# A change to a kernel

A Trainium2 kernel in raw Bass. Each change is traced through the code before it is run; then its result is given, and at the end why.

## The inputs

From the reference program:

~~~python
kernel_name = 'mk_seq_postln_d1_jaxref_r4_b9217c'
_drawn_inputs = setup_inputs
def setup_inputs(seed: int=0):
    np.random.seed(seed)
    _w = jnp.asarray
    def _L0_attn_setup():
        import jax, jax.numpy as jnp
        import numpy as np
        B, S, D = (2, 512, 1024)
        NH, NKV = (32, 8)
        HD = D // NH
        NREP = NH // NKV
        SCALE = HD ** (-0.5)
        key = jax.random.key(seed)
        kx, kq, kk, kv, ko = jax.random.split(key, 5)
        s = 0.02
        return {'x': jax.random.normal(kx, (B, S, D), dtype=jnp.float32), 'wq': jax.random.normal(kq, (D, NH * HD), dtype=jnp.float32) * s, 'wk': jax.random.normal(kk, (D, NKV * HD), dtype=jnp.float32) * s, 'wv': jax.random.normal(kv, (D, NKV * HD), dtype=jnp.float32) * s, 'wo': jax.random.normal(ko, (NH * HD, D), dtype=jnp.float32) * s}
    _L0_attn_in = _L0_attn_setup()
    def _L0_ffn_setup():
        import jax, jax.numpy as jnp
        import numpy as np
        B, S, IN, OUT = (4, 512, 1024, 1024)
        E, K, R = (8, 2, 16)
        CAP_FACTOR = 3.0
        ALPHA = 1.0 / R
        LN_EPS = 1e-05
        key = jax.random.key(seed)
        ks = jax.random.split(key, 6)
        return {'x': jax.random.normal(ks[0], (B, S, IN), dtype=jnp.float32), 'weight': jax.random.normal(ks[1], (OUT, IN), dtype=jnp.float32) * 0.02, 'lora_A': jax.random.normal(ks[2], (E, IN, R), dtype=jnp.float32) / np.sqrt(R), 'lora_B': jax.random.normal(ks[3], (E, R, OUT), dtype=jnp.float32) * 0.02, 'gw1': jax.random.normal(ks[4], (4 * E, IN), dtype=jnp.float32) * 0.02, 'gb1': jnp.zeros((4 * E,), dtype=jnp.float32), 'ln_gamma': jnp.ones((4 * E,), dtype=jnp.float32), 'ln_beta': jnp.zeros((4 * E,), dtype=jnp.float32), 'gw2': jax.random.normal(ks[5], (E, 4 * E), dtype=jnp.float32) * 0.02, 'gb2': jnp.zeros((E,), dtype=jnp.float32)}
    _L0_ffn_in = _L0_ffn_setup()
    _d = {'L0_attn_x': _L0_attn_in['x'], 'L0_attn_wq': _L0_attn_in['wq'], 'L0_attn_wk': _L0_attn_in['wk'], 'L0_attn_wv': _L0_attn_in['wv'], 'L0_attn_wo': _L0_attn_in['wo'], 'L0_ffn_weight': _L0_ffn_in['weight'], 'L0_ffn_lora_A': _L0_ffn_in['lora_A'], 'L0_ffn_lora_B': _L0_ffn_in['lora_B'], 'L0_ffn_gw1': _L0_ffn_in['gw1'], 'L0_ffn_gb1': _L0_ffn_in['gb1'], 'L0_ffn_ln_gamma': _L0_ffn_in['ln_gamma'], 'L0_ffn_ln_beta': _L0_ffn_in['ln_beta'], 'L0_ffn_gw2': _L0_ffn_in['gw2'], 'L0_ffn_gb2': _L0_ffn_in['gb2']}
    _x0 = _d['L0_attn_x']
    _d['L0_attn_x'] = jax.random.normal(jax.random.fold_in(jax.random.key(seed), 1), (2, 2048, 1024), dtype=_x0.dtype)
    del _x0
    return _d
def setup_inputs(seed=0):
    import zlib
    import numpy as np
    out = dict(_drawn_inputs(seed))
    spreads = {'L0_ffn_gb1': (0.0, 0.8),
     'L0_ffn_ln_gamma': (1.0, 0.6),
     'L0_ffn_ln_beta': (0.0, 0.8),
     'L0_ffn_gb2': (0.0, 0.369)}
    factors = {'L0_attn_wq': 5.303,
     'L0_attn_wk': 5.276,
     'L0_ffn_lora_A': 3.626,
     'L0_ffn_lora_B': 3.624,
     'L0_ffn_gw1': 4.077,
     'L0_ffn_gw2': 4.125}
    for name, (base, spread) in spreads.items():
        noise = np.random.default_rng([zlib.crc32(name.encode()), seed]).standard_normal(out[name].shape)
        drawn = base * np.exp(spread * noise) if base else spread * noise
        out[name] = jnp.asarray(drawn.astype(out[name].dtype))
    for name, factor in factors.items():
        out[name] = (out[name] * factor).astype(out[name].dtype)
    return out
~~~

## The kernel

This version passes the check below. Parts that the changes do not touch are left out, as marked.

~~~python
import concourse.bass as bass
from concourse import mybir
from collections import namedtuple
from contextlib import ExitStack
import numpy as np
F32 = mybir.dt.float32
F32R = mybir.dt.float32r
BF16 = mybir.dt.bfloat16
I32 = mybir.dt.int32
U32 = mybir.dt.uint32
ALU = mybir.AluOpType
ACT = mybir.ActivationFunctionType
AX = mybir.AxisListType
P = 128
BANK = 512
B, S, D = 2, 2048, 1024
N = B * S
NH, NKV, HD = 32, 8, 32
REP = NH // NKV
KC = D // P
SCALE = HD ** -0.5
NEG = -1e30
E, R, TOPK = 8, 16, 2
GH = 4 * E
CAPACITY = int(3.0 * N / E)
LN_EPS = 1e-5
def make_identity(pool, ident, sem):
    pool.memset(ident[:, :], 0.0).then_inc(sem, 1)
    pool.wait_ge(sem, 1)
    pool.affine_select(out=ident[:, :], in_=ident[:, :], compare_op=ALU.not_equal, fill=1.0,
                       base=0, pattern=[[-1, P]], channel_multiplier=1).then_inc(sem, 1)
def matmul3(pe, out, lhs_hi, lhs_lo, rhs_hi, rhs_lo, first, last):
# ... lines 33 to 39 stand in the diff
    KV = NKV * HD
    WC = D + 2 * KV
    QG, KG, VG = D // P, KV // P, SUB
    G = QG + KG + VG
    GB = 7
    WB = 3
    T_AT = 4
    assert G % GB == 0 and G % 2 == 0
# ... lines 48 to 62 stand in the diff
        w_lo_done = sem("p1_w_lo_done")
        x_in = [sem(f"p1_x_in{k}") for k in range(KC)]
        xT_hi_done = sem("p1_xT_hi_done")
        xT_lo_done = sem("p1_xT_lo_done")
        group_done = sem("p1_group_done")
        out_hi_done = sem("p1_out_hi_done")
        evacuated = sem("p1_evacuated")
        stored = [sem(f"p1_stored{i}") for i in range(2)]
        HALF = (QG + KG) // 2 * 32 + VG // 2 * 16
# ... lines 72 to 80 stand in the diff
                if k >= WB:
                    sp.wait_ge(w_lo_done, k - WB + 1)
                rows = slice(k * P, (k + 1) * P)
# ... lines 84 to 90 stand in the diff
                    if g < QG + KG:
                        hi, lo, r = (q_hi, q_lo, g) if g < QG else (k_hi, k_lo, g - QG)
                        rows = slice(r * P, (r + 1) * P)
                        sp.dma_start(hi[rows, cols], out_hi[:, g % 2, :].bitcast(F32)).then_inc(stored[g % 2], 16)
                        sp.dma_start(lo[rows, cols], out_lo[:, g % 2, :].bitcast(F32)).then_inc(stored[g % 2], 16)
                    else:
                        s = g - QG - KG
                        sp.dma_start(v_d[:, :, bass.ds(t * SUB + s, 1), :].rearrange("g p t d -> p g (t d)"),
                                     v_out[:, g % 2, :].rearrange("p (g d) -> p g d", d=HD)
                                     ).then_inc(stored[g % 2], 16)
# ... lines 101 to 106 stand in the diff
            for k in range(KC):
                sp.wait_ge(xT_lo_done, k + 1)
                load_x(1, k)
            tile(0)
            with sp.Fori(0, NT // 2 - 2) as i:
                tile(2 * i + 1)
# ... lines 113 to 123 stand in the diff
                    cols = slice(g * P, (g + 1) * P)
                    return matmul3(pe, bank[:, :], w_hi[:, k, cols], w_lo[:, k, cols],
                                   xh[:, k, :], xl[:, k, :], k == 0, k == KC - 1)
# ... lines 127 to 139 stand in the diff
                for g in range(GB):
                    done = product(0, g, k)
                    if k == KC - 1:
                        done.then_inc(group_done, 1)
            tile(0, 0, begin=GB)
# ... lines 145 to 153 stand in the diff
            def tile(t, par, last=False):
                for g in range(G):
                    if g < QG + KG:
                        act.wait_ge(stored[g % 2], stored_before(t, g))
                        act.wait_ge(group_done, t * G + g + 1)
                        act.activation(out_hi[:, g % 2, :], acc[g % GB][:, :], ACT.Copy).then_inc(out_hi_done, 1)
                    if T_AT <= g < T_AT + KC and not last:
                        split_x(t + 1, 1 - par, g - T_AT)
            for k in range(KC):
                split_x(0, 0, k)
                act.wait_ge(w_in[k % WB], 48 * (k // WB + 1))
                act.activation(w_hi[:, k, :], w_raw[:, k % WB, :], ACT.Copy).then_inc(w_hi_done, 1)
            tile(0, 0)
            with act.Fori(0, NT // 2 - 1) as i:
# ... lines 168 to 175 stand in the diff
                                  ALU.subtract).then_inc(xT_lo_done, 1)
            def tile(t, par, last=False):
                for g in range(G):
                    bank = acc[g % GB]
                    if g < QG + KG:
                        dve.wait_ge(out_hi_done, t * (QG + KG) + g + 1)
                        dve.tensor_tensor(out_lo[:, g % 2, :], bank[:, :], out_hi[:, g % 2, :].bitcast(F32),
                                          ALU.subtract).then_inc(evacuated, 1)
                    else:
                        dve.wait_ge(stored[g % 2], stored_before(t, g))
                        dve.wait_ge(group_done, t * G + g + 1)
# ... lines 187 to 192 stand in the diff
                dve.tensor_tensor(w_lo[:, k, :], w_raw[:, k % WB, :], w_hi[:, k, :].bitcast(F32),
                                  ALU.subtract).then_inc(w_lo_done, 1)
            tile(0, 0)
            with dve.Fori(0, NT // 2 - 1) as i:
# ... lines 197 to 207 stand in the diff
            self.den0 = until_split.enter_context(nc.sbuf_tensor("p3_den0", [P, S // 4], F32))
        self.a_lo0 = sb("p3_a_lo0", [P, KC, P], F32R)
        with ExitStack() as until_last_chunks:
            tmp = lambda name, shape, dt=F32: until_last_chunks.enter_context(nc.sbuf_tensor(name, shape, dt))
            self.q_st0 = tmp("p2_q_st0", [P, S // BANK, REP, BANK], F32R)
            self.k_st0 = tmp("p2_k_st0", [P, S], F32R)
            self.v0 = tmp("p2_v0", [P, S // P, HD])
            self.q_st1 = tmp("p2_q_st1", [P, S // BANK, REP, BANK], F32R)
        with ExitStack() as after_wo:
            tmp = lambda name, shape, dt=F32: after_wo.enter_context(nc.sbuf_tensor(name, shape, dt))
# ... lines 218 to 251 left out
    def vector(self, dve):
        def split_wo(n):
            dve.wait_ge(self.wo_in[n], 16)
            dve.tensor_copy(self.wo_hi[:, n, :], self.wo_raw[n][:, :]).then_inc(self.wo_hi_done, 1)
            dve.wait_ge(self.wo_hi_done, n + 1)
            dve.tensor_tensor(self.wo_lo[:, n, :], self.wo_raw[n][:, :], self.wo_hi[:, n, :].bitcast(F32), ALU.subtract
                              ).then_inc(self.wo_lo_done, 1)
        dve.wait_ge(self.den_in[0], 64)
        dve.reciprocal(self.den0[:, :], self.den0[:, :]).then_inc(self.rec_done[0], 1)
        for n in range(4):
            split_wo(n)
        dve.wait_ge(self.a_in, 16 * (1 + REP))
        dve.tensor_tensor(self.a_raw[:, :, :], self.a_raw[:, :, :], self.recip[:, :, :], ALU.mult).then_inc(self.a_done, 1)
        for n in range(4, KC):
            split_wo(n)
        dve.wait_ge(self.a_done, 1)
        dve.tensor_copy(self.a_hi0[:, :, :], self.a_raw[:, :, :]).then_inc(self.a_hi_done, 1)
# ... lines 269 to 275 stand in the diff
    CK = 512
    NK = S // CK
    SUB = CK // P
    NT = S // P
    ROWS = 3 * HD
    STEPS = [(c, t) for c in range(NC) for t in range(2 * c + 2)]
    NS = len(STEPS)
# ... lines 283 to 292 left out
    PB = 22
# ... lines 294 to 316 left out
    ITEMS = []
# ... lines 318 to 320 left out
    NI = len(ITEMS)
    def item_heads(i):
        return SUB // key_tiles(*(ITEMS[i][k] for k in (1, 3, 4)))
    def item_keys(i):
        return P * key_tiles(*(ITEMS[i][k] for k in (1, 3, 4)))
    def item_width(i):
        return CK if ITEMS[i][0] == "maxrow" else item_heads(i) * item_keys(i)
    def items_read(i):
        return sum(item[0] == "score" for item in ITEMS[:i + 1])
# ... lines 330 to 336 stand in the diff
            for i in range(i0, i1):
                out[s0 + (i - i0) * (s1 - s0) // (i1 - i0)].append((i // NI, i % NI))
        return out
    STEADY = place([(0, AHEAD), (NS, NI + AHEAD)])
    OPENING = place([(0, FIRST_AHEAD)] + [(FIRST_STEP[2 * c] - 2, ROW_AT[c] + 1) for c in range(1, NK)]
                    + [(NS, NI + AHEAD)])
    CLOSING = [[(ahead, i) for ahead, i in items if not ahead] for items in STEADY]
    QM = 3
    bank_of = lambda i: i % QM
    bank_user = lambda i: i - QM if i >= QM else max(x for x in range(NI) if x % QM == i) - NI
# ... lines 347 to 350 left out
    def at_least(engine, semaphore, value):
        if value > 0:
            engine.wait_ge(semaphore, value)
    ctx = ExitStack()
    with ctx:
# ... lines 356 to 380 stand in the diff
        m_in = [[sem(f"p2_m_in{i}_{c}") for c in range(NK)] for i in range(2)]
        item_done = sem("p2_item_done")
        item_read = sem("p2_item_read")
        neg_done = sem("p2_neg_done")
        max_done = sem("p2_max_done")
        scored = sem("p2_scored")
        exp_done = sem("p2_exp_done")
        slot_done = sem("p2_slot_done")
        added = sem("p2_added")
# ... lines 390 to 392 left out
        def over(engine):
            engine.wait_ge(slot_done, NG * NSL)
            engine.wait_ge(chunk_done, (NG - 1) * NCHUNK + LAST_SUMS.chunks[NC])
            engine.wait_ge(o_read, NG * NC)
            for i in range(2):
                engine.wait_ge(o_stored[i], 16 * NG * NC)
        def banks_read(pe):
# ... lines 400 to 426 stand in the diff
                sp.dma_start(aT_d[bass.ds(g * P, P), cols], o_raw[c % 2][:, 0:CQ]).then_inc(o_stored[c % 2], 16)
                sp.dma_start(den_d[bass.ds(g * REP, REP), cols], o_raw[c % 2][0:P:HD, CQ:2 * CQ]
                             ).then_inc(o_stored[c % 2], 16)
            def group(n, par, placed, load=True, more=True, last=False):
                b, g = batch_head(n)
                b1, g1 = batch_head(n + 1)
                b2, g2 = batch_head(n + 2)
# ... lines 434 to 455 left out
                for _, what, c in sorted(events):
# ... lines 457 to 462 left out
                    elif what == "reciprocals":
                        opening.send_reciprocals(sp)
                    elif what == "load wo":
                        if c > 1:
                            sp.wait_ge(scored, n * NS + FIRST_STEP[2 * (c // 2)])
                        opening.load_wo(sp, c)
                    elif what == "next rows":
# ... lines 470 to 500 stand in the diff
            group(NG - 2, 0, STEADY, load=False)
# ... lines 502 to 507 stand in the diff
            pool.memset(mask_k[:, :], 0.0).then_inc(ident_done, 1)
            pool.wait_ge(ident_done, 4)
            pool.tensor_copy(ident_bf[:, :], ident[:, :]).then_inc(consts_done, 1)
            pool.affine_select(out=mask_q[:, :], in_=mask_q[:, :], compare_op=ALU.is_ge, fill=NEG,
# ... lines 512 to 517 stand in the diff
                    for t in range(1, plan.pooled[c]):
                        s = FIRST_STEP[c] + t
                        pool.wait_ge(exp_done, n * NS + s + 1)
                        if t == 1:
                            at_least(pool, chunk_done, n * NCHUNK + max(0, plan.chunks[c] - 1))
# ... lines 523 to 527 left out
                                               ALU.add).then_inc(added, 1)
            group(0, SUMS)
# ... lines 530 to 564 stand in the diff
                if t == 0 and c % 2 == 0:
                    pe.wait_ge(m_in[par][c // 2], q_loads(n, par) // 3)
                keys, q0, pair = k_st[par][0:ROWS + 1, t * P:(t + 1) * P], (c % 2) * CQ, km[s % 2]
                if t >= 2 * c:
                    first = t - 2 * c
                    for x in range(1, first - 1, -1):
                        four = pair[:, x, :].rearrange("p (h q) -> p h q", h=REP)
                        last = pe.matmul(four, keys, q_st[par][0:ROWS + 1, c // 2, :, q0 + x * P:q0 + (x + 1) * P],
                                         start=True, stop=x > first)
                    last = pe.matmul(four, ident_bf[:, :], mask_k[:, :].unsqueeze(1).to_broadcast([P, REP, P]),
                                     start=False, stop=True)
                else:
                    for x in range(2):
                        two = pair[:, x, :].rearrange("p (h q) -> p h q", h=2)
                        last = pe.matmul(two, keys, q_st[par][0:ROWS + 1, c // 2, 2 * x:2 * x + 2, q0:q0 + CQ],
# ... lines 580 to 586 left out
            def values(n, par, sl, plan):
                c, steps = SLOTS[sl]
                if sl == 0:
                    pe.wait_ge(v_in[par], q_loads(n, par) // 3)
                pe.wait_ge(exp_done, n * NS + steps[-1] + 1)
                if steps[0] == FIRST_STEP[c]:
                    at_least(pe, o_read, n * NC + c)
                for s in steps:
                    t = STEPS[s][1]
                    last = weighted(v[par][:, t, :], probs[(n * NS + s) % PB], 0, offset(s), t == 0)
                    if not plan.on_pool(s):
                        last = weighted(ones[:, :], probs[(n * NS + s) % PB], CQ, offset(s), False)
                last.then_inc(slot_done, 1)
                if t == 2 * c + 1 and plan.pooled[c]:
                    pe.wait_ge(added, n * NADD + plan.adds_before[c + 1])
                    weighted(ones[:, :], psums[c % 2], CQ, 0, False).then_inc(chunk_done, 1)
            def group(n, par, placed, plan=SUMS):
                for sl, (_, steps) in enumerate(SLOTS):
# ... lines 605 to 623 stand in the diff
            values(NG - 1, 1, NSL - 1, LAST_SUMS)
        def scalar(act):
# ... lines 626 to 632 left out
            def negate(m, i):
                c = ITEMS[i][1]
                act.wait_ge(item_done, m * NI + i + 1)
                act.activation(neg_max[c][:, :], qm[bank_of(i)][0:REP * SUB, 0:P], ACT.Copy, scale=-1.0
                               ).then_inc(neg_done, 1)
# ... lines 638 to 667 left out
                    elif started:
                        output(n - 1, NC - 1, SUMS)
# ... lines 670 to 705 stand in the diff
        self.engine, self.semaphore, self.held, self.base, self.n = engine, semaphore, held, 0, 0
    def start(self, base):
        self.base, self.n = base, 0
    def link(self, instruction):
        self.n += 1
        instruction.then_inc(self.semaphore, 1)
        self.engine.wait_ge(self.semaphore, self.base + self.n)
    def hold(self):
        self.engine.sem_inc(self.held, 1)
def feed_forward(nc, sem, opening, over, banks_read, x, aT_d, wT, ag, lora_B, gw2T_in, rows_in, den_d, rec_d, y_d, yTh_d, yTl_d, low_d, out):
    ER = E * R
    AG = ER + GH
    NT = N // P
    HALF = D // 2
    ROWS = 3 * GH + E
    x_t = x.rearrange("b (t p) d -> (b t) p d", p=P)
    out_t = out.rearrange("b (t p) d -> (b t) p d", p=P)
    y_t = y_d.rearrange("(t p) d -> t p d", p=P)
    ctx = ExitStack()
# ... lines 725 to 731 stand in the diff
        experts_i = sb("p3_experts_i", [P, E], I32)
        ag_w = sb("p3_ag_w", [P, KC, 2 * AG], F32R)
# ... lines 734 to 740 stand in the diff
        a_hi = [opening.a_hi0, sb("p3_a_hi1", [P, KC, P], F32R)]
        a_lo = [opening.a_lo0, sb("p3_a_lo1", [P, KC, P], F32R)]
# ... lines 743 to 776 left out
        YB, TB = 4, 3
# ... lines 778 to 793 left out
        ident_done, pool_const = sem("p3_ident_done"), sem("p3_pool_const")
# ... lines 795 to 828 left out
        REC_AT = 7
# ... lines 830 to 1310 left out
def build(nc, xT, wT, ag, gw2T, rows, x, wq, wk, wv, wo, lora_B, out):
    dram = lambda name, shape: nc.dram_tensor(name, shape, F32, kind="Internal").ap()
    q_hi, q_lo = dram("q_hi", [D, N]), dram("q_lo", [D, N])
    k_hi, k_lo = dram("k_hi", [NKV * HD, N]), dram("k_lo", [NKV * HD, N])
    v_d = dram("v", [NKV, P, N // P, HD])
    aT_d = dram("attended_T", [D, N])
    den_d, rec_d = dram("denominators", [NH, N]), dram("reciprocals", [NH, N])
    y_d = dram("y", [N, D])
    yTh_d, yTl_d = dram("yT_hi", [N // P, P, KC, P]), dram("yT_lo", [N // P, P, KC, P])
# ... lines 1320 to 1333 stand in the diff
        def _(pool):
            attention.gpsimd(pool)
# ... lines 1336 to 1349 stand in the diff
_OUT = ((B, S, D), "float32")
def kernel(**inputs):
    import numpy as _np
    import concourse.bacc as _bacc
    from concourse.bass_utils import run_bass_kernel_spmd as _run
    given = {name: _np.asarray(a) for name, a in inputs.items()}
# ... lines 1356 to 1363 left out
    laid.update((name, given[name]) for name in _INS)
    nc = _bacc.Bacc("TRN2", target_bir_lowering=False, num_devices=1)
    arrays, args = {}, []
    for name, a in laid.items():
        a = _np.ascontiguousarray(a)
        arrays[f"in_{name}"] = a
        args.append(nc.dram_tensor(f"in_{name}", a.shape, mybir.dt.from_np(a.dtype), kind="ExternalInput").ap())
    args.append(nc.dram_tensor("out", _OUT[0], mybir.dt.from_np(_np.dtype(_OUT[1])), kind="ExternalOutput").ap())
    build(nc, *args)
    return _run(nc, [arrays], core_ids=[0]).results[0]["out"]
~~~

## The check

Each version is built for the chip and then run in the instruction-level simulator with its race detector on. The run must end, and the outputs must be finite and agree with the reference within bounds. A version can fail by a data race, a semaphore race, a deadlock, NaN or inf, wrong values, a read of memory that it has not written, or a refusal by the build. The simulator fills memory that was never written with NaN and refuses most reads of bytes that still belong to an earlier tile. The race detector takes semaphore waits and drains, with what follows from them, as order. Queue order serves between TensorE's matmuls and transposes, except in the row-tile case below; on another engine it does not order a compute instruction's write after an earlier compute instruction's read, whatever the distance. It also counts as data races, when nothing orders them, two engines on one PSUM bank and 32-partition quadrant, reads included; two matmuls from different row tiles of one tiling mode into one bank and quadrant; and two Pool instructions in which different Q7 cores both read or both write the same 16 partitions, the cores being counted from each operand's start partition. A wait on an engine's compute instruction covers its earlier compute instructions. Most reads of SBUF or PSUM bytes last written under another tensor's name are refused, padding included.

## Change 1, to the kernel above

~~~diff
--- before.py
+++ after.py
@@ -33,7 +33,11 @@
     pe.matmul(out, lhs_hi, rhs_hi, start=first, stop=False)
     pe.matmul(out, lhs_hi, rhs_lo, start=False, stop=False)
     return pe.matmul(out, lhs_lo, rhs_hi, start=False, stop=last)
-def project_qkv(nc, sem, xT, wq, wk, wv, q_hi, q_lo, k_hi, k_lo, v_d):
+Programs = namedtuple("Programs", "sync gpsimd tensor scalar vector")
+Projected = namedtuple("Projected", "weights_split last_tile first_batch_stored all_stored products_done banks_free")
+class Ahead:
+    sync = tensor = vector = None
+def project_qkv(nc, sem, ahead, xT, wq, wk, wv, q_hi, q_lo, k_hi, k_lo, v_d):
     TT = 512
     NT = N // TT
     SUB = TT // P
@@ -48,15 +52,16 @@
     ctx = ExitStack()
     with ctx:
         sb = lambda name, shape, dt: ctx.enter_context(nc.sbuf_tensor(name, shape, dt))
-        w_hi = sb("p1_w_hi", [P, KC, WC], F32R)
-        w_lo = sb("p1_w_lo", [P, KC, WC], F32R)
         w_raw = sb("p1_w_raw", [P, WB, WC], F32)
         x_raw = sb("p1_x_raw", [P, KC, TT], F32)
-        xT_hi = [sb(f"p1_xT_hi{i}", [P, KC, TT], F32R) for i in range(2)]
-        xT_lo = [sb(f"p1_xT_lo{i}", [P, KC, TT], F32R) for i in range(2)]
+        xT_hi, xT_lo = [sb("p1_xT_hi0", [P, KC, TT], F32R)], [sb("p1_xT_lo0", [P, KC, TT], F32R)]
         out_hi = sb("p1_out_hi", [P, 2, TT], F32R)
         out_lo = sb("p1_out_lo", [P, 2, TT], F32R)
         v_out = sb("p1_v_out", [P, 2, KV], F32)
+        xT_hi.append(sb("p1_xT_hi1", [P, KC, TT], F32R))
+        xT_lo.append(sb("p1_xT_lo1", [P, KC, TT], F32R))
+        w_hi = sb("p1_w_hi", [P, KC, WC], F32R)
+        w_lo = sb("p1_w_lo", [P, KC, WC], F32R)
         acc = [ctx.enter_context(nc.psum_tensor(f"p1_acc{i}", [P, BANK], F32)) for i in range(GB)]
         w_in = [sem(f"p1_w_in{i}") for i in range(WB)]
         w_hi_done = sem("p1_w_hi_done")
@@ -72,9 +77,22 @@
         def stored_before(t, g):
             n = g // 2
             return t * HALF + min(n, (QG + KG) // 2) * 32 + max(0, n - (QG + KG) // 2) * 16
-        block = ctx.enter_context(nc.Block())
-        @block.sync
-        def _(sp):
+        def weights_split(engine):
+            engine.wait_ge(w_lo_done, KC)
+        def last_tile(engine):
+            engine.wait_ge(xT_lo_done, NT * KC)
+            engine.wait_ge(group_done, (NT - 1) * G)
+        def first_batch_stored(engine):
+            for i in range(2):
+                engine.wait_ge(stored[i], NT // B * HALF)
+        def all_stored(engine):
+            for i in range(2):
+                engine.wait_ge(stored[i], NT * HALF)
+        def products_done(engine):
+            engine.wait_ge(group_done, NT * G)
+        def banks_free(engine, groups):
+            engine.wait_ge(evacuated, (NT - 1) * G + groups)
+        def sync(sp):
             def load_x(t, k):
                 sp.dma_start(x_raw[:, k, :], xT[k * P:(k + 1) * P, bass.ds(t * TT, TT)]).then_inc(x_in[k], 16)
             def load_w(k):
@@ -84,7 +102,7 @@
                 sp.dma_start(w_raw[:, k % WB, 0:D], wq[rows, :]).then_inc(w_in[k % WB], 16)
                 sp.dma_start(w_raw[:, k % WB, D:D + KV], wk[rows, :]).then_inc(w_in[k % WB], 16)
                 sp.dma_start(w_raw[:, k % WB, D + KV:WC], wv[rows, :]).then_inc(w_in[k % WB], 16)
-            def tile(t, load=True):
+            def tile(t, load=True, last=False):
                 for g in range(G):
                     sp.wait_ge(evacuated, t * G + g + 1)
                     cols = bass.ds(t * TT, TT)
@@ -101,6 +119,8 @@
                     if T_AT < g <= T_AT + KC and load:
                         sp.wait_ge(xT_lo_done, (t + 1) * KC + g - T_AT)
                         load_x(t + 2, g - T_AT - 1)
+                    if last:
+                        ahead.sync(sp, g)
             for k in range(KC):
                 load_x(0, k)
                 load_w(k)
@@ -113,11 +133,8 @@
                 tile(2 * i + 2)
             tile(NT - 3)
             tile(NT - 2, load=False)
-            tile(NT - 1, load=False)
-            for i in range(2):
-                sp.wait_ge(stored[i], NT * HALF)
-        @block.tensor
-        def _(pe):
+            tile(NT - 1, load=False, last=True)
+        def tensor(pe):
             def product(par, g, k):
                 xh, xl, bank = xT_hi[par], xT_lo[par], acc[g % GB]
                 if g < QG + KG:
@@ -127,13 +144,15 @@
                 rows = slice((g - QG - KG) * P, (g - QG - KG + 1) * P)
                 return matmul3(pe, bank[:, 0:KV], xh[:, k, rows], xl[:, k, rows],
                                w_hi[:, k, D + KV:WC], w_lo[:, k, D + KV:WC], k == 0, k == KC - 1)
-            def tile(t, par, begin=0):
+            def tile(t, par, begin=0, last=False):
                 pe.wait_ge(xT_lo_done, (t + 1) * KC)
                 for g in range(begin, G):
                     pe.wait_ge(evacuated, t * G + g + 1 - GB)
                     for k in range(KC):
                         done = product(par, g, k)
                     done.then_inc(group_done, 1)
+                    if last:
+                        ahead.tensor(pe, g)
             for k in range(KC):
                 pe.wait_ge(w_lo_done, k + 1)
                 pe.wait_ge(xT_lo_done, k + 1)
@@ -145,9 +164,8 @@
             with pe.Fori(0, NT // 2 - 1) as i:
                 tile(2 * i + 1, 1)
                 tile(2 * i + 2, 0)
-            tile(NT - 1, 1)
-        @block.scalar
-        def _(act):
+            tile(NT - 1, 1, last=True)
+        def scalar(act):
             def split_x(t, par, k):
                 act.wait_ge(x_in[k], 16 * t + 16)
                 act.activation(xT_hi[par][:, k, :], x_raw[:, k, :], ACT.Copy).then_inc(xT_hi_done, 1)
@@ -168,8 +186,7 @@
                 tile(2 * i + 1, 1)
                 tile(2 * i + 2, 0)
             tile(NT - 1, 1, last=True)
-        @block.vector
-        def _(dve):
+        def vector(dve):
             def split_x(t, par, k):
                 dve.wait_ge(xT_hi_done, t * KC + k + 1)
                 dve.tensor_tensor(xT_lo[par][:, k, :], x_raw[:, k, :], xT_hi[par][:, k, :].bitcast(F32),
@@ -187,6 +204,8 @@
                         dve.tensor_copy(v_out[:, g % 2, :], bank[:, 0:KV]).then_inc(evacuated, 1)
                     if T_AT <= g < T_AT + KC and not last:
                         split_x(t + 1, 1 - par, g - T_AT)
+                    if last:
+                        ahead.vector(dve, g)
             for k in range(KC):
                 split_x(0, 0, k)
                 dve.wait_ge(w_hi_done, k + 1)
@@ -197,11 +216,22 @@
                 tile(2 * i + 1, 1)
                 tile(2 * i + 2, 0)
             tile(NT - 1, 1, last=True)
-Programs = namedtuple("Programs", "sync gpsimd tensor scalar vector")
+        return (Programs(sync, None, tensor, scalar, vector),
+                Projected(weights_split, last_tile, first_batch_stored, all_stored, products_done, banks_free))
 class Opening:
     def __init__(self, nc, sem, ctx, wo, aT_d, den_d, rec_d):
         self.wo, self.aT_d, self.den_d, self.rec_d = wo, aT_d, den_d, rec_d
         sb = lambda name, shape, dt=F32: ctx.enter_context(nc.sbuf_tensor(name, shape, dt))
+        with ExitStack() as until_over:
+            tmp = lambda name, shape, dt=F32: until_over.enter_context(nc.sbuf_tensor(name, shape, dt))
+            NK, SUB = S // BANK, BANK // P
+            self.part_max = [tmp(f"p2_part_max{c}", [P, REP, SUB, c + 1]) for c in range(NK)]
+            self.row_max = [tmp(f"p2_row_max{c}", [P, REP * SUB]) for c in range(NK)]
+            self.neg_max = [tmp(f"p2_neg_max{c}", [REP * SUB, P], F32R) for c in range(NK)]
+            self.ident = tmp("p2_ident", [P, P])
+            self.ident_bf, self.mask_q, self.mask_k = (tmp(f"p2_{n}", [P, P], BF16) for n in ("ident_bf", "mask_q", "mask_k"))
+            self.ones = tmp("p2_ones", [P, HD])
+        self.x_sb0, self.p3_ident = sb("p3_x0", [P, D]), sb("p3_ident", [P, P])
         self.a_raw, self.recip = sb("p3_a_raw", [P, KC, P]), sb("p3_recip", [P, KC, P])
         self.a_hi0 = sb("p3_a_hi0", [P, KC, P], F32R)
         with ExitStack() as until_split:
@@ -269,7 +299,7 @@
         dve.wait_ge(self.a_hi_done, 1)
         dve.tensor_tensor(self.a_lo0[:, :, :], self.a_raw[:, :, :], self.a_hi0[:, :, :].bitcast(F32), ALU.subtract
                           ).then_inc(self.a_lo_done, 1)
-def attend(nc, sem, opening, q_hi, q_lo, k_hi, k_lo, v_d, aT_d, den_d):
+def attend(nc, sem, opening, ahead, projected, q_hi, q_lo, k_hi, k_lo, v_d, aT_d, den_d):
     NG = B * NKV
     CQ = 256
     NC = S // CQ
@@ -330,7 +360,9 @@
     NR = items_read(NI - 1)
     AHEAD = NI // 2
     ROW_AT = [ITEMS.index(("maxrow", c)) for c in range(NK)]
-    FIRST_AHEAD = ROW_AT[0] + 1
+    BETWEEN = {9: 2, 10: 5, 11: 5, 12: 4, 13: 4}
+    FIRST_AHEAD = sum(BETWEEN.values())
+    assert ROW_AT[0] == FIRST_AHEAD - BETWEEN[13] - 1 and FIRST_AHEAD < ROW_AT[1]
     def place(marks):
         out = [[] for _ in range(NS)]
         for (s0, i0), (s1, i1) in zip(marks, marks[1:]):
@@ -356,25 +388,21 @@
         sb = lambda name, shape, dt: ctx.enter_context(nc.sbuf_tensor(name, shape, dt))
         ps = lambda name, shape: ctx.enter_context(nc.psum_tensor(name, shape, F32))
         rest_of_q = sb("p2_rest_of_q", [P, S // P * HD + BANK * REP], F32)
-        ident = sb("p2_ident", [P, P], F32)
-        ident_bf = sb("p2_ident_bf", [P, P], BF16)
-        mask_q = sb("p2_mask_q", [P, P], BF16)
-        mask_k = sb("p2_mask_k", [P, P], BF16)
-        ones = sb("p2_ones", [P, HD], F32)
+        ident, ident_bf, mask_q, mask_k, ones = (opening.ident, opening.ident_bf, opening.mask_q, opening.mask_k,
+                                                 opening.ones)
+        part_max, row_max, neg_max = opening.part_max, opening.row_max, opening.neg_max
         q_st = [opening.q_st0, opening.q_st1]
         k_st = [opening.k_st0, sb("p2_k_st1", [P, S], F32R)]
         v = [opening.v0, sb("p2_v1", [P, NT, HD], F32)]
         probs = [sb(f"p2_probs{i}", [P, REP, CQ], F32) for i in range(PB)]
         psums = [sb(f"p2_psums{i}", [P, REP, CQ], F32) for i in range(2)]
-        part_max = [sb(f"p2_part_max{c}", [P, REP, SUB, c + 1], F32) for c in range(NK)]
-        row_max = [sb(f"p2_row_max{c}", [P, REP * SUB], F32) for c in range(NK)]
-        neg_max = [sb(f"p2_neg_max{c}", [REP * SUB, P], F32R) for c in range(NK)]
         o_raw = [sb(f"p2_o_raw{i}", [P, 2 * CQ], F32) for i in range(2)]
         qm = [ps(f"p2_qm{i}", [P, BANK]) for i in range(QM)]
         km = [ps(f"p2_km{i}", [P, 2, BANK]) for i in range(2)]
         o_ps = ps("p2_o", [P, BANK])
         ident_done = sem("p2_ident_done")
         consts_done = sem("p2_consts_done")
+        ones_done = sem("p2_ones_done")
         q_in = [[sem(f"p2_q_in{i}_{c}") for c in range(NK)] for i in range(2)]
         k_in = [[sem(f"p2_k_in{i}_{c}") for c in range(NK)] for i in range(2)]
         v_in = [sem(f"p2_v_in{i}") for i in range(2)]
@@ -400,27 +428,38 @@
             pe.wait_ge(item_read, NG * NR)
             pe.wait_ge(neg_done, NG * NK)
             pe.wait_ge(o_read, NG * NC)
+        def load_q(sp, b, g, par, c):
+            rows, cols = bass.ds(g * P, P), bass.ds(b * S + c * CK, CK)
+            for at, src in ((0, q_hi), (HD, q_lo), (2 * HD, q_hi)):
+                sp.dma_start(q_st[par][at:at + HD, c, :, :].bitcast(F32),
+                             src[rows, cols].rearrange("(h d) t -> d h t", d=HD)).then_inc(q_in[par][c], 16)
+        def load_k(sp, b, g, par, c):
+            rows, cols = bass.ds(g * HD, HD), bass.ds(b * S + c * CK, CK)
+            for at, src in ((0, k_hi), (HD, k_hi), (2 * HD, k_lo)):
+                sp.dma_start(k_st[par][at:at + HD, c * CK:(c + 1) * CK].bitcast(F32), src[rows, cols]
+                             ).then_inc(k_in[par][c], 16)
+        def load_v(sp, b, g, par):
+            sp.dma_start(v[par][:, :, :],
+                         v_d[bass.ds(g, 1), :, bass.ds(b * NT, NT), :].rearrange("g p t d -> (g p) t d")
+                         ).then_inc(v_in[par], 16)
+        def send_max(sp, m, par, c):
+            sp.wait_ge(neg_done, m * NK + c + 1)
+            sp.dma_start(q_st[par][ROWS:ROWS + 1, c, :, :].bitcast(F32),
+                         neg_max[c][:, :].bitcast(F32)).then_inc(m_in[par][c], 16)
+        def loads_ahead(sp, g):
+            if g == 1:
+                projected.last_tile(sp)
+                projected.first_batch_stored(sp)
+            if 1 <= g <= NK:
+                load_k(sp, 0, 0, 0, g - 1)
+                load_q(sp, 0, 0, 0, g - 1)
+            if g == NK + 1:
+                load_v(sp, 0, 0, 0)
+            if g == 12:
+                send_max(sp, 0, 0, 0)
         def sync(sp):
             def batch_head(n):
                 return n // NKV % B, n % NKV
-            def load_q(b, g, par, c):
-                rows, cols = bass.ds(g * P, P), bass.ds(b * S + c * CK, CK)
-                for at, src in ((0, q_hi), (HD, q_lo), (2 * HD, q_hi)):
-                    sp.dma_start(q_st[par][at:at + HD, c, :, :].bitcast(F32),
-                                 src[rows, cols].rearrange("(h d) t -> d h t", d=HD)).then_inc(q_in[par][c], 16)
-            def load_k(b, g, par, c):
-                rows, cols = bass.ds(g * HD, HD), bass.ds(b * S + c * CK, CK)
-                for at, src in ((0, k_hi), (HD, k_hi), (2 * HD, k_lo)):
-                    sp.dma_start(k_st[par][at:at + HD, c * CK:(c + 1) * CK].bitcast(F32), src[rows, cols]
-                                 ).then_inc(k_in[par][c], 16)
-            def load_v(b, g, par):
-                sp.dma_start(v[par][:, :, :],
-                             v_d[bass.ds(g, 1), :, bass.ds(b * NT, NT), :].rearrange("g p t d -> (g p) t d")
-                             ).then_inc(v_in[par], 16)
-            def send_max(m, par, c):
-                sp.wait_ge(neg_done, m * NK + c + 1)
-                sp.dma_start(q_st[par][ROWS:ROWS + 1, c, :, :].bitcast(F32),
-                             neg_max[c][:, :].bitcast(F32)).then_inc(m_in[par][c], 16)
             def store_o(n, b, g, c):
                 sp.wait_ge(o_read, n * NC + c + 1)
                 cols = bass.ds(b * S + c * CQ, CQ)
@@ -470,31 +509,27 @@
                         opening.load_next_rows(sp)
                     elif what == "load q":
                         sp.wait_ge(scored, n * NS + FIRST_STEP[2 * c + 2])
-                        load_q(b2, g2, par, c)
+                        load_q(sp, b2, g2, par, c)
                     elif what == "load k":
                         sp.wait_ge(scored, n * NS + FIRST_STEP[NC - 1] + SUB * (c + 1))
-                        load_k(b2, g2, par, c)
+                        load_k(sp, b2, g2, par, c)
                     elif what == "load v":
                         sp.wait_ge(slot_done, n * NSL)
-                        load_v(b1, g1, 1 - par)
+                        load_v(sp, b1, g1, 1 - par)
                     elif what == "store o":
                         store_o(n, b, g, c)
                     elif what == "store o before":
                         store_o(n - 1, *before, c)
                     elif what == "max":
-                        send_max(n, par, c)
+                        send_max(sp, n, par, c)
                     else:
-                        send_max(n + 1, 1 - par, c)
+                        send_max(sp, n + 1, 1 - par, c)
+            projected.products_done(sp)
+            projected.all_stored(sp)
             for c in range(NK):
-                load_k(0, 0, 0, c)
-                load_q(0, 0, 0, c)
-                if c == 1:
-                    load_v(0, 0, 0)
-                    send_max(0, 0, 0)
-            for c in range(NK):
-                load_k(0, 1, 1, c)
-                load_q(0, 1, 1, c)
-            load_v(0, 1, 1)
+                load_k(sp, 0, 1, 1, c)
+                load_q(sp, 0, 1, 1, c)
+            load_v(sp, 0, 1, 1)
             group(0, 0, OPENING)
             for n in range(1, NG - 2):
                 group(n, n % 2, STEADY)
@@ -502,6 +537,7 @@
             group(NG - 1, 1, CLOSING, load=False, more=False, last=True)
             store_o(NG - 1, B - 1, NKV - 1, NC - 1)
         def gpsimd(pool):
+            projected.weights_split(pool)
             make_identity(pool, ident, ident_done)
             pool.memset(ones[:, :], 1.0).then_inc(consts_done, 1)
             pool.memset(mask_q[:, :], 0.0).then_inc(ident_done, 1)
@@ -512,6 +548,14 @@
                                base=0, pattern=[[-1, P]], channel_multiplier=1).then_inc(consts_done, 1)
             pool.affine_select(out=mask_k[:, :], in_=mask_k[:, :], compare_op=ALU.is_ge, fill=NEG,
                                base=0, pattern=[[1, P]], channel_multiplier=-1).then_inc(consts_done, 1)
+            pool.wait_ge(consts_done, 4)
+            for i in range(2):
+                if i == 0:
+                    projected.last_tile(pool)
+                else:
+                    pool.wait_ge(ones_done, 1)
+                    projected.products_done(pool)
+                pool.memset(k_st[i][ROWS:ROWS + 1, :].bitcast(F32), 1.0).then_inc(ones_done, 1)
             def group(n, plan):
                 for c in range(NC):
                     sums = psums[c % 2]
@@ -530,35 +574,46 @@
             for n in range(1, NG - 1):
                 group(n, SUMS)
             group(NG - 1, LAST_SUMS)
+        def score_item(pe, m, par, i):
+            user = bank_user(i)
+            if ITEMS[user][0] == "maxrow":
+                at_least(pe, neg_done, (m if user >= 0 else m - 1) * NK + ITEMS[user][1] + 1)
+            else:
+                at_least(pe, item_read, (m if user >= 0 else m - 1) * NR + items_read(user % NI))
+            bank = qm[bank_of(i)]
+            if ITEMS[i][0] == "maxrow":
+                c = ITEMS[i][1]
+                pe.wait_ge(max_done, m * NK + c + 1)
+                pe.transpose(bank[0:REP * SUB, 0:P], row_max[c][:, :], ident[:, :]).then_inc(item_done, 1)
+                return
+            _, c, h, sub, j = ITEMS[i]
+            if (h, sub, j) == (0, 0, 0):
+                pe.wait_ge(q_in[par][c], q_loads(m, par))
+                pe.wait_ge(k_in[par][c], q_loads(m, par))
+            keys = item_keys(i)
+            heads = item_heads(i)
+            for x in range(heads):
+                last = pe.matmul(bank[:, x * keys:(x + 1) * keys], q_st[par][0:ROWS, c, h + x, sub * P:(sub + 1) * P],
+                                 k_st[par][0:ROWS, j * CK:j * CK + keys], start=x == 0, stop=j < c)
+            if j == c:
+                diagonal = bank[:, 0:heads * keys].rearrange("p (h k) -> p h k", h=heads)[:, :, keys - P:keys]
+                last = pe.matmul(diagonal, ident_bf[:, :], mask_q[:, :].unsqueeze(1).to_broadcast([P, heads, P]),
+                                 start=False, stop=True)
+            last.then_inc(item_done, 1)
+        def q_loads(m, par):
+            return 24 * (m - par) + 48
+        def items_ahead(pe, g):
+            if g not in BETWEEN:
+                return
+            first = sum(n for at, n in BETWEEN.items() if at < g)
+            if first == 0:
+                pe.wait_ge(ident_done, 2)
+                pe.wait_ge(consts_done, 4)
+            for i in range(first, first + BETWEEN[g]):
+                if i < QM:
+                    projected.banks_free(pe, 8 + i)
+                score_item(pe, 0, 0, i)
         def tensor(pe):
-            def item(m, par, i):
-                user = bank_user(i)
-                if ITEMS[user][0] == "maxrow":
-                    at_least(pe, neg_done, (m if user >= 0 else m - 1) * NK + ITEMS[user][1] + 1)
-                else:
-                    at_least(pe, item_read, (m if user >= 0 else m - 1) * NR + items_read(user % NI))
-                bank = qm[bank_of(i)]
-                if ITEMS[i][0] == "maxrow":
-                    c = ITEMS[i][1]
-                    pe.wait_ge(max_done, m * NK + c + 1)
-                    pe.transpose(bank[0:REP * SUB, 0:P], row_max[c][:, :], ident[:, :]).then_inc(item_done, 1)
-                    return
-                _, c, h, sub, j = ITEMS[i]
-                if (h, sub, j) == (0, 0, 0):
-                    pe.wait_ge(q_in[par][c], q_loads(m, par))
-                    pe.wait_ge(k_in[par][c], q_loads(m, par))
-                keys = item_keys(i)
-                heads = item_heads(i)
-                for x in range(heads):
-                    last = pe.matmul(bank[:, x * keys:(x + 1) * keys], q_st[par][0:ROWS, c, h + x, sub * P:(sub + 1) * P],
-                                     k_st[par][0:ROWS, j * CK:j * CK + keys], start=x == 0, stop=j < c)
-                if j == c:
-                    diagonal = bank[:, 0:heads * keys].rearrange("p (h k) -> p h k", h=heads)[:, :, keys - P:keys]
-                    last = pe.matmul(diagonal, ident_bf[:, :], mask_q[:, :].unsqueeze(1).to_broadcast([P, heads, P]),
-                                     start=False, stop=True)
-                last.then_inc(item_done, 1)
-            def q_loads(m, par):
-                return 24 * (m - par) + 48
             def scores(n, par, s):
                 c, t = STEPS[s]
                 at_least(pe, exp_done, n * NS + s - 1)
@@ -605,19 +660,18 @@
                     for s in steps:
                         leading = 1 if s == steps[0] else 0
                         for ahead, i in placed[s][:leading]:
-                            item(n + ahead, (par + ahead) % 2, i)
+                            score_item(pe, n + ahead, (par + ahead) % 2, i)
                         scores(n, par, s)
                         for ahead, i in placed[s][leading:]:
-                            item(n + ahead, (par + ahead) % 2, i)
+                            score_item(pe, n + ahead, (par + ahead) % 2, i)
                     if sl > 0:
                         values(n, par, sl - 1, plan)
                     elif n > 0:
                         values(n - 1, 1 - par, NSL - 1, SUMS)
-            pe.wait_ge(ident_done, 2)
-            pe.wait_ge(consts_done, 6)
-            for i in range(FIRST_AHEAD):
-                item(0, 0, i)
+            projected.banks_free(pe, 14)
+            pe.wait_ge(ones_done, 1)
             group(0, 0, OPENING)
+            pe.wait_ge(ones_done, 2)
             for n in range(1, NG - 1):
                 group(n, n % 2, STEADY)
             group(NG - 1, 1, CLOSING, LAST_SUMS)
@@ -670,36 +724,39 @@
             for i in range(FIRST_AHEAD):
                 if ITEMS[i][0] == "maxrow":
                     negate(0, i)
+            projected.products_done(act)
             group(0, OPENING)
             for n in range(1, NG - 1):
                 group(n, STEADY)
             group(NG - 1, CLOSING, LAST_SUMS)
             output(NG - 1, NC - 1, LAST_SUMS)
+        def max_item(dve, m, i):
+            if ITEMS[i][0] == "maxrow":
+                return
+            _, c, h, sub, j = ITEMS[i]
+            heads = item_heads(i)
+            dve.wait_ge(item_done, m * NI + i + 1)
+            dve.reduce_max(part_max[c][:, h:h + heads, sub, j], qm[bank_of(i)][:, 0:item_width(i)].rearrange(
+                "p (h k) -> p h k", h=heads), AX.X).then_inc(item_read, 1)
+            if (h + heads, sub, j) == (REP, SUB - 1, c):
+                dve.wait_ge(item_read, m * NR + items_read(i))
+                dve.reduce_max(row_max[c][:, :], part_max[c][:, :, :, :].rearrange("p h s j -> p (h s) j"), AX.X).then_inc(max_done, 1)
+        def maxima_ahead(dve, g):
+            if g in BETWEEN:
+                first = sum(n for at, n in BETWEEN.items() if at < g)
+                for i in range(first, first + BETWEEN[g]):
+                    max_item(dve, 0, i)
         def vector(dve):
-            def item(m, i):
-                if ITEMS[i][0] == "maxrow":
-                    return
-                _, c, h, sub, j = ITEMS[i]
-                heads = item_heads(i)
-                dve.wait_ge(item_done, m * NI + i + 1)
-                dve.reduce_max(part_max[c][:, h:h + heads, sub, j], qm[bank_of(i)][:, 0:item_width(i)].rearrange(
-                    "p (h k) -> p h k", h=heads), AX.X).then_inc(item_read, 1)
-                if (h + heads, sub, j) == (REP, SUB - 1, c):
-                    dve.wait_ge(item_read, m * NR + items_read(i))
-                    dve.reduce_max(row_max[c][:, :], part_max[c][:, :, :, :].rearrange("p h s j -> p (h s) j"), AX.X).then_inc(max_done, 1)
             def group(n, placed):
                 for items in placed:
                     for ahead, i in items:
-                        item(n + ahead, i)
-            for i in range(2):
-                dve.memset(k_st[i][ROWS:ROWS + 1, :].bitcast(F32), 1.0).then_inc(consts_done, 1)
-            for i in range(FIRST_AHEAD):
-                item(0, i)
+                        max_item(dve, n + ahead, i)
             group(0, OPENING)
             for n in range(1, NG - 1):
                 group(n, STEADY)
             group(NG - 1, CLOSING)
             opening.vector(dve)
+        ahead.sync, ahead.tensor, ahead.vector = loads_ahead, items_ahead, maxima_ahead
         return Programs(sync, gpsimd, tensor, scalar, vector), over, banks_read
 class Chain:
     def __init__(self, engine, semaphore, held):
@@ -725,7 +782,7 @@
     with ctx:
         sb = lambda name, shape, dt=F32: ctx.enter_context(nc.sbuf_tensor(name, shape, dt))
         ps = lambda name, shape: ctx.enter_context(nc.psum_tensor(name, shape, F32))
-        ident = sb("p3_ident", [P, P])
+        ident = opening.p3_ident
         ones = sb("p3_ones", [P, P])
         eps = sb("p3_eps", [P, 1])
         experts = sb("p3_experts", [P, E])
@@ -734,7 +791,7 @@
         gw2T = sb("p3_gw2T", [GH, E])
         rows = sb("p3_rows", [P, ROWS])
         wm_raw = sb("p3_wm_raw", [P, D])
-        x_sb = [sb(f"p3_x{i}", [P, D]) for i in range(2)]
+        x_sb = [opening.x_sb0, sb("p3_x1", [P, D])]
         y = [sb(f"p3_y{i}", [P, D]) for i in range(2)]
         a_raw = opening.a_raw
         recip = opening.recip
@@ -1320,14 +1377,17 @@
     low_d = dram("low", [N // P, P, E * R])
     with ExitStack() as ctx:
         sem = lambda name: ctx.enter_context(nc.semaphore(name))
-        project_qkv(nc, sem, xT, wq, wk, wv, q_hi, q_lo, k_hi, k_lo, v_d)
+        ahead = Ahead()
+        projection, projected = project_qkv(nc, sem, ahead, xT, wq, wk, wv, q_hi, q_lo, k_hi, k_lo, v_d)
         opening = Opening(nc, sem, ctx, wo, aT_d, den_d, rec_d)
-        attention, over, banks_read = attend(nc, sem, opening, q_hi, q_lo, k_hi, k_lo, v_d, aT_d, den_d)
+        attention, over, banks_read = attend(nc, sem, opening, ahead, projected, q_hi, q_lo, k_hi, k_lo, v_d,
+                                               aT_d, den_d)
         mixing = feed_forward(nc, sem, opening, over, banks_read, x, aT_d, wT, ag, lora_B, gw2T, rows, den_d, rec_d,
                               y_d, yTh_d, yTl_d, low_d, out)
         block = ctx.enter_context(nc.Block())
         @block.sync
         def _(sp):
+            projection.sync(sp)
             attention.sync(sp)
             mixing.sync(sp)
         @block.gpsimd
@@ -1336,14 +1396,17 @@
             mixing.gpsimd(pool)
         @block.tensor
         def _(pe):
+            projection.tensor(pe)
             attention.tensor(pe)
             mixing.tensor(pe)
         @block.scalar
         def _(act):
+            projection.scalar(act)
             attention.scalar(act)
             mixing.scalar(act)
         @block.vector
         def _(dve):
+            projection.vector(dve)
             attention.vector(dve)
             mixing.vector(dve)
 _INS = ["L0_attn_x", "L0_attn_wq", "L0_attn_wk", "L0_attn_wv", "L0_attn_wo", "L0_ffn_lora_B"]
~~~

### Trace

1. The hunks in order.
- `Projected` and `Ahead` are added, `Programs` moves up, and `project_qkv` takes `ahead`.
- Phase-1 SBUF order becomes w_raw, x_raw, xT_hi0, xT_lo0, out_hi, out_lo, v_out, xT_hi1, xT_lo1, w_hi, w_lo.
- The phase-1 `nc.Block()` goes. Six wait helpers use `w_lo_done`, `xT_lo_done`, `group_done`, `stored` and `evacuated`.
- SP, PE and DVE call the `ahead` hooks in the last tile. The final `stored` wait moves.
- `Opening` gains a freed scope `until_over` (part_max, row_max, neg_max, ident, masks, ones), then `x_sb0` and `p3_ident`.
- `FIRST_AHEAD` becomes 20. `ones_done` is new.
- Group-0 loads move to `loads_ahead`. Group-1 loads wait on `products_done` and `all_stored`.
- Pool waits on `weights_split` and takes over the `k_st` ones row.
- `score_item` and `max_item` are hoisted. PE waits on `banks_free(14)` and `ones_done`; ACT waits on `products_done`.
- All phases share one block.

2. Counts. NT = 8, G = 8+2+4 = 14, HALF = 5·32+2·16 = 192. `evacuated` ends at 112, which is `banks_free(pe, 14)` = 98+14. `consts_done` loses the two DVE memsets, so 6 becomes 4: ones, ident_bf and two masks. Pool's `ident_done` 4 is unchanged.

3. Phase-1 layout per partition in KiB, taking allocation as a stack (inferred from the reordering; the Trainium skill does not say). w_raw 0–18, x_raw 18–34, xT_hi0 34–50, xT_lo0 50–66, out_hi 66–70, out_lo 70–74, v_out 74–76, xT_hi1 76–92, xT_lo1 92–108, w_hi 108–156, w_lo 156–204. The total equals the old one.

4. `until_over` in bytes: part_max 64+128+192+256 = 640, row_max 256, neg_max 4·512 = 2048, ident 512, three bf16 tiles 768, ones 128, total 4352. It lies inside w_raw. The last readers of w_raw are ACT's copy (`w_hi_done`) and DVE's subtract, which waits on `w_hi_done`. Pool's `weights_split` waits for `w_lo_done` ≥ 8 before `make_identity`, which covers both. DVE writes part_max after `item_done`, and PE reached that point after `consts_done` 4, so the order carries through Pool. ACT's neg_max follows `item_done` in the same way.

5. After the scope closes, `x_sb0` (0–4096) and `p3_ident` (4096–4608) alias it and cover 4352 bytes plus some padding; a_raw starts at 4608. Is x_sb0 loaded before attention ends? The two tensors were formerly feed-forward allocations over attention's region, gated by `over`. The feed-forward lines are left out. The old ident, masks and max tiles sat in that same region, so no new kind of aliasing is printed.

6. Opening offsets in KiB: a_raw 4.5–8.5, recip to 12.5, a_hi0 to 16.5, den0 and a_lo0 16.5–20.5, q_st0 20.5–52.5, k_st0 52.5–60.5, v0 60.5–62.5, q_st1 62.5–94.5. q_st0, k_st0 and v0 overlay x_raw, xT_hi0 and xT_lo0 only, since 62.5 < 66. `last_tile` waits for `xT_lo_done` ≥ 64, so all x_raw reads are done, and `group_done` ≥ 98, so tile 6, the last with par 0, is finished. SP calls it at g = 1 before the first load. Those buffers are free at that point.

7. DRAM reads ahead. Batch 0 occupies tiles 0–3, and `first_batch_stored` asks for 768. Can later increments fill the count? At tile 7, g = 1, SP has waited `evacuated` ≥ 100. Group 0 of tile 7 needed `stored[0]` ≥ 7·192 and group 1 needed `stored[1]` ≥ 7·192. The value 768 was passed in order long before. The Trainium skill's page "DMA: Bandwidth & Descriptors" warns about a shared semaphore with DMAs in flight. In earlier tiles each slot is rewritten only after its full count, so 768 marks tile 3 exactly.

8. Group-1 loads. q_st1 (62.5–94.5) overlays xT_lo0, out_hi, out_lo, v_out, xT_hi1 and part of xT_lo1. `products_done` (112) and `all_stored` (1536) precede the loads, and the stores follow `evacuated`. k_st1 and v1 lie above 94.5, over xT1 or w, which only PE still reads, so `products_done` covers them. Pool's memset of k_st0 row 96 follows `last_tile`, and that of k_st1 follows `products_done`. Each touches a different partition from the DMA rows 0–95. The wait on `ones_done` 1 orders the two Pool instructions. The start partition 96 is quadrant-aligned, and the dtype is fp32 in SBUF, so the operand is legal for Pool.

9. probs, psums and o_raw overlay the end of xT_lo1, w_hi and w_lo. ACT writes probs after `products_done`. Pool writes psums after `products_done` and `exp_done`. o_raw is written by ACT later still. DVE's w_lo writes precede PE's products, so the order holds transitively.

10. PSUM. qm0–2 take banks 0–2, km banks 3–6 and o bank 7. Phase 1 uses acc[g%7], so groups 7, 8, 9 use banks 0–2 and groups 10–13 use banks 3–6. Item i < 3 waits for `evacuated` ≥ 98+8+i, meaning group 7+i is evacuated. For those groups DVE's subtract follows ACT's copy through `out_hi_done`. No later phase-1 group touches banks 0–2. At g = 9 items 0 and 1 run, and item 2 runs at g = 10. km is first written after `banks_free(14)`.

11. Deadlock? The assert gives ROW_AT[0] = 15, the last item of g = 12 (items 12–15).
- PE at g = 9 needs `evacuated` 106 and 107 (DVE groups 7, 8), plus `q_in[0][0]` 48, issued at SP g = 1.
- DVE at g = 9 evacuates and then waits on items 0 and 1. Item 3 at PE g = 10 needs `item_read` for item 0, which comes from DVE's g = 9 hook.
- Items 5 and 6 need reads of items 2 and 3 in DVE's g = 10 hook. DVE reaches it after `group_done` 109, which PE raised earlier, and `stored_before(7,10)`, from SP's g = 8 store after `evacuated` 107.
- Item 15 needs `max_done` 1, which follows chunk 0's last score item. That item precedes 15, and DVE reaches its g = 12 hook with `group_done` 111 and SP's g = 10 store.
- ACT finishes phase 1 at g = 9 and enters `negate(0, 15)`.
- SP at g = 12 waits for `neg_done` 1 after its own store. SP's g = 13 store comes later and only `all_stored` needs it. DVE's g = 13 needs only the g = 11 store.
- Item 18 waits on `neg_done` 1. Item 11, the first of chunk 1, needs `q_in[0][1]`, issued at g = 2.
No cycle forms.

12. `send_max` writes partition 96 of q_st0 while the items read rows 0:96, so they are disjoint. `scores` reads the row after `m_in`. The k_st0 ones row is read after `ones_done` 1, and k_st1's after `ones_done` 2, before group 1's scores. Items ahead for group 1 read only `0:ROWS`.

13. Accumulation and row tiles. Items are issued between whole phase-1 groups into other banks and open with `start=x == 0`. Both inputs of every matmul start at partition 0, so no differing row tile arises. The removed block barrier also guarded the opening's wo and den loads. Those are issued in SP's last group, long after `all_stored`.

14. Weighing. No printed access lacks an order. The riskiest new access is the early load of q_st0, k_st0 and v0 over x_raw and xT0, closed by `projected.last_tile(sp)` with v0 ending at 62.5 KiB, below out_hi. The remaining risk lies in the unseen timing of the x_sb0 load and in padding. The forecast is a pass.

Verdict before the run: it passes the check (chance of passing: 66 in 100).

### Result

The version failed with a data race.

~~~text
RaceCondition: Serialization hazard (Pool instruction with Q7 core 0 writing SBUF partitions 96-111 then Pool instruction with Q7 core 6 writing SBUF partitions 96-111): the earlier instruction is Pool instruction #15 and engine Pool is only synchronized with Pool instructions through #14 when the current instruction issues; two Q7 cores both reading, or both writing, the same 16 SBUF partitions at the same time can corrupt data and hang the Pool engine (seen on trn2 hardware). Make the Pool engine wait for the earlier instruction's completion before it issues the current one.
Earlier instruction:
I-2676 :  PL Memset wait:S[p1_group_done]>=112 out=[dt.float32@p2_k_st1_set+196608:[[2048, 1], [1, 2048]]] mode=Const constant=1065353216  update:S[p2_ones_done]++1
Current instruction:
I-2678 :  PL TensorTensor wait:S[p2_exp_done]>=4 out=[dt.float32@p2_psums1_set:[[1024, 128], [1, 1024]]] in=[dt.float32@p2_probs2_set:[[1024, 128], [1, 1024]], dt.float32@p2_probs3_set:[[1024, 128], [1, 1024]]] op=AluOpType.add  update:S[p2_added]++1
~~~

## Trying a fix

The earlier instruction, Pool #15, is the `memset` of `k_st[1][ROWS:ROWS + 1, :]`: offset 196608 is row 96 at 2048 elements a row. Counted from start partition 96, Q7 core 0 writes partitions 96-111. The current instruction adds `probs2` and `probs3` into `psums1`, step 3 of group 0, `exp_done` 4; from partition 0, core 6 writes 96-111. Change 1 moved the ones-row memsets from DVE to Pool. Its loop waits for `ones_done` 1 only before the second memset, so Pool never waits for the second. `exp_done` brings no such order either: PE waits for `ones_done` 2 only after group 0. A repair can make Pool wait for its second memset before any add. One wait after the loop covers every add; the earlier Pool constants are already covered by `consts_done` 4.

~~~diff
--- before.py
+++ after.py
@@ -557,4 +557,5 @@
                     projected.products_done(pool)
                 pool.memset(k_st[i][ROWS:ROWS + 1, :].bitcast(F32), 1.0).then_inc(ones_done, 1)
+            pool.wait_ge(ones_done, 2)
             def group(n, plan):
                 for c in range(NC):
~~~

Both increments of `ones_done` come from Pool memsets ahead of the new wait, and the second needs only `products_done`, so the wait ends and no cycle is added. It orders the message's pair and all later Pool adds behind the memset. No count, tile or address changes. The remaining risk is a second fault hidden behind this one, likely in the left-out feed-forward lines that use `x_sb0` and `p3_ident` at their new addresses. Chance of passing: 80 in 100.

The patched version passed the check.

The run confirms that the added wait removes the reported race, and the check reported no other fault; the patched version was not run on a chip. The patch cures the fault and gives up only the overlap of the second memset with the first add. The forecast's "the second needs only `products_done`" is false: it also waits for `ones_done` 1. Moving PE's `pe.wait_ge(ones_done, 2)` before `group(0, 0, OPENING)` should order the pair too; no run tested that.

## Why change 1 failed

The rule comes from the check: two Pool instructions must not, unordered, have different Q7 cores both write, or both read, the same 16 partitions; tensors and bytes do not matter. Before the change these memsets ran on DVE, so the add had no such neighbour. The message reports corruption and hangs on trn2. The Trainium skill's "GPSIMD Engine Reference" agrees that consecutive Pool instructions are no barrier between cores.

The trace in hindsight. Step 8 looked only backwards from the memsets: "The wait on `ones_done` 1 orders the two Pool instructions." It then treated partition 96 as a legality matter, "quadrant-aligned", and did not ask which Pool instruction follows the second memset.

Step 9 reached that instruction, "Pool writes psums after `products_done` and `exp_done`", but tested only byte reuse over w_hi and w_lo.

The printed code showed the gap: a Pool wait stands before each of the two memsets, and none on `ones_done` 2 before `group(0, SUMS)`, where the patched version has it. Step 12 itself placed PE's wait for `ones_done` 2 only "before group 1's scores".

Step 14's "No printed access lacks an order" is therefore false. The counts and sizes in steps 2, 4 and 6 hold. The trace named no second fault, and the run showed none.

To carry over. When an instruction is added to Pool or moved there, check it against every Pool instruction before and after it, not only its neighbours. The two need an order by waits or an explicit drain whenever different Q7 cores, counted from each operand's start partition, both write, or both read, the same 16 partitions, even in different tensors. A transitive order counts only if the other engine's wait comes before the increment being relied on.
